# A change to a kernel

A Trainium2 kernel in raw Bass. Each change is traced through the code before it is run; then its result is given, and at the end why.

## The inputs

From the reference program:

~~~python
kernel_name = 'mk_decoder_postln_d1_seqx_r2_1d0daa'
~~~

The reference program's inputs, by name, type and shape:

~~~text
x: float32 [8, 224, 512]
ctx_768: float32 [8, 750, 384]
L0_attn_norm_w: float32 [512]
L0_attn_Wq: float32 [512, 1024]
L0_attn_Wkv: float32 [512, 2048]
L0_attn_Wo: float32 [1024, 512]
L0_attn_q_gamma: float32 [16, 64]
L0_attn_k_gamma: float32 [16, 64]
L0_xattn_Wq: float32 [512, 1024]
L0_xattn_Wk: float32 [384, 1024]
L0_xattn_Wv: float32 [384, 1024]
L0_xattn_Wo: float32 [1024, 512]
L0_xattn_bo: float32 [512]
L0_ffn_w_gate: float32 [2048, 512]
L0_ffn_w_up: float32 [2048, 512]
L0_ffn_w_down: float32 [512, 2048]
~~~

## The kernel

This version passes the check below. Parts that the changes do not touch are left out, as marked.

~~~python
from contextlib import ExitStack
import concourse.bass as bass
from concourse import mybir
ALU = mybir.AluOpType
ACT = mybir.ActivationFunctionType
AX = mybir.AxisListType
F32 = mybir.dt.float32
F32R = mybir.dt.float32r
I32 = mybir.dt.int32
BF16 = mybir.dt.bfloat16
P = 128
BANK = 512
# ... lines 13 to 17 left out
RSQRT_GUESS = float(0x5F3759DF)
RSQRT_LINKS = 11
# ... lines 20 to 26 left out
class Chain:
    def __init__(self, eng, sem, per_step):
        self.eng, self.sem, self.per, self.n = eng, sem, per_step, 0
    def step(self, at):
        self.at, self.n = at, 0
    def link(self, ins):
        self.n += 1
        ins.then_inc(self.sem, 1)
        self.eng.wait_ge(self.sem, self.at(self.per, self.n))
    def end(self):
        assert self.n == self.per, (self.n, self.per)
def counter(b, g, steps):
    return lambda per, k: b * per + (g * steps * per + k)
def f32(ap):
    return ap.bitcast(F32)
def make_identity(pool, ident, made):
    pool.memset(ident[:, :], 0.0).then_inc(made, 1)
    pool.wait_ge(made, 1)
    pool.affine_select(out=ident[:, :], in_=ident[:, :], compare_op=ALU.not_equal, fill=1.0, base=0,
                       pattern=[[-1, P]], channel_multiplier=1).then_inc(made, 1)
def self_attention(nc, x, norm_w, Wq, Wkv, Wo, q_gamma, k_gamma, acc, x1):
    B, N, DM = x.shape
    H, D = q_gamma.shape
    HG = H // GROUPS
    NP = HG // 2
    GC = HG * D
    KC = DM // P
    R = N // 2
    VP = 3 * D
    assert GC == BANK and D == HALF and R <= P
    with ExitStack() as ctx:
        def sb(name, shape, dt=F32):
            return ctx.enter_context(nc.sbuf_tensor("sa_" + name, shape, dt))
        def sem(name):
            return ctx.enter_context(nc.semaphore("sa_" + name))
        bank = [ctx.enter_context(nc.psum_tensor(f"sa_bank{i}", [P, BANK], F32)) for i in range(8)]
# ... lines 63 to 67 left out
        wnorm = sb("wnorm", [R, DM])
        gam = sb("gam", [P, 2, H])
        xin = sb("xin", [R, 2, DM])
        res = sb("res", [R, 2, DM])
        xn = sb("xn", [R, 2, DM])
        sq = sb("sq", [R, 2, DM])
# ... lines 74 to 78 left out
        newton = sb("newton", [R, 2 * HG])
# ... lines 80 to 96 left out
        y = sb("y", [R, 2, DM])
        stats = sb("stats", [R, 2, 6])
        mv = sb("mv", [R, 2, 2])
        rs = sb("rs", [R, 2])
# ... lines 101 to 110 left out
        plan = Banks([(u, i % 8) for i, u in enumerate(order)])
# ... lines 112 to 119 left out
        made = sem("made")
        consts = sem("consts")
# ... lines 122 to 143 left out
        y_done = sem("y_done")
        stored = sem("stored")
        y_free = sem("y_free")
        own = sem("own")
# ... lines 148 to 158 left out
        def _(sp):
            sp.dma_start(wnorm[:, :], norm_w.unsqueeze(0).to_broadcast([R, DM])).then_inc(consts, 16)
            for half in range(2):
                for t, gamma in enumerate((q_gamma, k_gamma)):
                    sp.dma_start(gam[HALF * half:HALF * half + D, t, :],
                                 gamma.rearrange("h d -> d h"),
                                 allow_slow_non_contiguous=True).then_inc(consts, 16)
            for g in range(GROUPS):
                c0 = g * GC
                blocks = [Wq[:, c0:c0 + GC], Wkv[:, c0:c0 + GC], Wkv[:, H * D + c0:H * D + c0 + GC], Wo[c0:c0 + GC, :]]
                for i, w in enumerate(blocks):
# ... lines 170 to 183 left out
        def _(pool):
            make_identity(pool, ident, made)
            pool.sem_inc(y_free, 1)
            pool.memset(zeros[:, :], 0.0).then_inc(made, 1)
            pool.wait_ge(made, 3)
            for t, value in ((v_hi, 1.0), (v_lo, 0.0)):
                pool.memset(t[:, :, :, D:2 * D].bitcast(F32), value).then_inc(pads, 1)
            for g in range(GROUPS):
                with pool.Fori(0, B) as b:
                    at = counter(b, g, B)
                    for p in range(NP):
# ... lines 195 to 197 left out
                        pool.tensor_tensor(o_hi[:, p, :], o32[:, p % 2, :], zeros[:, :], ALU.add).then_inc(o_hi_done, 1)
                        pool.wait_ge(o_hi_done, at(NP, p + 1))
                        pool.tensor_tensor(o_lo[:, p, :], o32[:, p % 2, :], f32(o_hi[:, p, :]), ALU.subtract).then_inc(o_split, 1)
                    for c in range(2):
                        pool.wait_ge(drained[slot[f"Y{c}"]], drained_count(f"Y{c}", at))
                    if g:
                        pool.wait_ge(y_done, b * 2 + 2)
# ... lines 205 to 210 left out
        def _(pe):
            pe.wait_ge(made, 2)
# ... lines 213 to 223 left out
            def project(at):
                for t in range(2):
                    pe.wait_ge(drained[slot[f"XT{t}"]], drained_count(f"XT{t}", at))
                for c in range(2):
                    for i, t in enumerate("QKV"):
# ... lines 229 to 231 left out
                        for n, (xs, ws, k) in enumerate(passes):
# ... lines 233 to 249 left out
            def scores(h, at):
# ... lines 251 to 254 left out
                for c in range(2):
                    for n, qs in enumerate((q_hi, q_lo)):
# ... lines 257 to 259 left out
            def values(h, at):
# ... lines 261 to 268 left out
                for n, (vs, pp, c) in enumerate(passes):
# ... lines 270 to 275 left out
            def project_out(at):
                pe.wait_ge(o_split, at(NP, NP))
                for c in range(2):
# ... lines 279 to 281 left out
                    for n, (os, ws, p) in enumerate(passes):
# ... lines 283 to 303 left out
        def _(act):
# ... lines 305 to 383 left out
        def _(dve):
            chain = Chain(dve, own, 3 * (1 + RSQRT_LINKS) + NP)
            ln_chain = Chain(dve, ln_own, 4 + RSQRT_LINKS)
            def norm_rows(at):
                dve.wait_ge(ss_done, at(2, 2))
                chain.link(dve.tensor_scalar(ms[:, :], ss[:, :], 1.0 / DM, RMS_EPS, ALU.mult, ALU.add))
                rsqrt(dve, chain, ms[:, :], rstd[:, :], newton[:, 0:2])
                for c in range(2):
                    dve.scalar_tensor_tensor(xn[:, c, :], xin[:, c, :], rstd[:, c:c + 1], wnorm[:, :],
                                             ALU.mult, ALU.mult).then_inc(xn_done, 1)
            def norm_heads(c, at):
                for i in range(2):
                    dve.wait_ge(sq_done, at(4, 2 * c + i + 1))
                    dve.tensor_reduce(ssq[:, i, :], sq[:, i, :].rearrange("r (h d) -> r h d", d=D), AX.X, ALU.add).then_inc(sq_used, 1)
                dve.wait_ge(sq_used, at(4, 2 * c + 2))
                sums_q = ssq[:, :, :].rearrange("r t h -> r (t h)")
                chain.link(dve.tensor_scalar(sums_q, sums_q, 1e-24, None, ALU.max))
                rsqrt(dve, chain, sums_q, rq[:, :, :].rearrange("r t h -> r (t h)"), newton[:, :])
                rows = ps(f"Q{c}")[0:R, :].rearrange("r (h d) -> r h d", d=D)
                dve.tensor_tensor(qr[:, c, :, :, :], rows.unsqueeze(2).to_broadcast([R, HG, 2, D]),
                                  rq[:, 0, :].unsqueeze(2).unsqueeze(3).to_broadcast([R, HG, 2, D]),
                                  ALU.mult).then_inc(drained[slot[f"Q{c}"]], 1)
                rows = ps(f"K{c}")[0:R, :].rearrange("r (h d) -> r h d", d=D)
                dve.tensor_tensor(kr[:, c, :].rearrange("r (h d) -> r h d", d=D), rows,
                                  rq[:, 1, :].unsqueeze(2).to_broadcast([R, HG, D]), ALU.mult).then_inc(drained[slot[f"K{c}"]], 1)
            def split_qk(p, at):
                u = f"TQ{p}"
                dve.wait_ge(t_hi_done, at(2 * HG, 4 * p + 2))
                for h in (2 * p, 2 * p + 1):
                    lo = dve.scalar_tensor_tensor(q_lo[:, h, :], ps(u)[:, (h % 2) * N:(h % 2) * N + N],
                                                  gam[:, 0, g * HG + h:g * HG + h + 1], f32(q_hi[:, h, :]), ALU.mult, ALU.subtract)
                lo.then_inc(drained[slot[u]], 1)
                u = f"TK{p}"
                for h in (2 * p, 2 * p + 1):
                    p0 = HALF * (h % 2)
                    dve.wait_ge(t_hi_done, at(2 * HG, 4 * p + h % 2 + 3))
                    lo = dve.scalar_tensor_tensor(k_st[HALF - p0:P - p0, h, :], ps(u)[p0:p0 + HALF, 0:N],
                                                  gam[p0:p0 + HALF, 1, g * HG + h:g * HG + h + 1], f32(k_st[p0:p0 + HALF, h, :]),
                                                  ALU.mult, ALU.subtract)
                lo.then_inc(drained[slot[u]], 1)
            def split_weights(h, at):
                dve.wait_ge(p_hi_done, at(HG, h + 1))
                dve.tensor_tensor(p_lo[:, h % 2, :], pr[:, h % 2, :], f32(p_hi[:, h % 2, :]), ALU.subtract).then_inc(p_split, 1)
            def normalise(p, at):
# ... lines 428 to 431 left out
                chain.link(dve.reciprocal(sums[:, p % 2, :], sums[:, p % 2, :]))
                dve.tensor_tensor(o32[0:HALF, p % 2, :], ps(u)[0:HALF, 0:N], sums[0:HALF, p % 2, :], ALU.mult)
                dve.tensor_tensor(o32[HALF:P, p % 2, :], ps(u)[HALF:P, N:2 * N], sums[HALF:P, p % 2, :],
                                  ALU.mult).then_inc(drained[slot[u]], 1)
            def finish(at):
                dve.wait_ge(res_in, at(16, 16))
                dve.wait_ge(y_free, at(1, 1))
                for c in range(2):
                    u = f"Y{c}"
                    dve.wait_ge(filled[slot[u]], filled_count(u, at))
                    dve.tensor_tensor(y[:, c, :], ps(u)[0:R, :], res[:, c, :], ALU.add).then_inc(drained[slot[u]], 1)
                if g:
                    for c in range(2):
                        dve.wait_ge(drained[slot[f"Y{c}"]], drained_count(f"Y{c}", at))
                    layernorm(dve, ln_chain, [y[:, 0, :], y[:, 1, :]], stats, mv, rs[:, :], newton[:, 0:2], y_done)
            for used in drained + [xn_done]:
                dve.sem_inc(used, 1)
            dve.wait_ge(consts, 16 * 5)
            dve.tensor_scalar(gam[:, :, :], gam[:, :, :], 1.0, float(D) ** 0.5, ALU.add, ALU.mult).then_inc(gam_ready, 1)
            dve.wait_ge(gam_ready, 1)
            for g in range(GROUPS):
                for i in range(4):
                    n = 4 * g + i
                    dve.wait_ge(w_hi_done, n + 1)
                    dve.tensor_tensor(w_lo[:, i], stage[:, n % 2], f32(w_hi[:, i]), ALU.subtract).then_inc(w_done, 1)
                with dve.Fori(0, B) as b:
                    at = counter(b, g, B)
                    chain.step(at)
                    ln_chain.step(counter(b, 0, B))
                    norm_rows(at)
                    for t in range(2):
                        u = f"XT{t}"
                        dve.wait_ge(xt_hi_done, at(2, t + 1))
                        dve.tensor_tensor(xt_lo[:, 2 * t:2 * t + 2, :], ps(u)[:, 0:2 * N].rearrange("p (k n) -> p k n", k=2),
                                          f32(xt_hi[:, 2 * t:2 * t + 2, :]), ALU.subtract).then_inc(drained[slot[u]], 1)
                    for c in range(2):
# ... lines 468 to 470 left out
                        dve.tensor_tensor(pair_view(v_lo, c), ps(u)[0:R, :].rearrange("r (p t d) -> r p t d", t=2, d=D),
                                          pair_view(v_hi, c).bitcast(F32), ALU.subtract).then_inc(drained[slot[u]], 1)
# ... lines 473 to 485 left out
                    chain.end()
                    if g:
                        ln_chain.end()
def cross_attention(nc, x1, ctx, Wq, Wk, Wv, Wo, bo, acc, x2):
    B, N, DM = x1.shape
    _, S, CD = ctx.shape
    H = Wq.shape[1] // HALF
    D = HALF
    HG = H // GROUPS
    NP = HG // 2
    GC = HG * D
    KC, CC = DM // P, CD // P
# ... lines 498 to 505 left out
    assert GC == BANK and R <= P and SH <= BANK and JC == 6 and SH % 2 == 0 and S % 2 == 0
    with ExitStack() as ctx_mem:
        def sb(name, shape, dt=F32):
            return ctx_mem.enter_context(nc.sbuf_tensor("ca_" + name, shape, dt))
        def sem(name):
            return ctx_mem.enter_context(nc.semaphore("ca_" + name))
        score_ps = {s: ctx_mem.enter_context(nc.psum_tensor(f"ca_ps_{s}", [P, 2 * BANK], F32)) for s in ("SA", "SB")}
        bank_ps = {s: ctx_mem.enter_context(nc.psum_tensor(f"ca_ps_{s}", [P, BANK], F32)) for s in ("T0", "T1", "T2", "O")}
# ... lines 514 to 518 left out
        w_hi = [sb(f"w_hi{i}", [P, k, GC], F32R) for i, k in enumerate(blocks_k)]
        w_lo = [sb(f"w_lo{i}", [P, k, GC], F32R) for i, k in enumerate(blocks_k)]
        bias = sb("bias", [R, DM])
        xin = sb("xin", [R, 2, DM])
        res = sb("res", [R, 2, DM])
        y = sb("y", [R, 2, DM])
# ... lines 525 to 541 left out
        stats = sb("stats", [R, 2, 6])
        mv = sb("mv", [R, 2, 2])
        rs = sb("rs", [R, 2])
        newton = sb("newton", [R, 2])
# ... lines 546 to 562 left out
        made = sem("made")
        consts = sem("consts")
# ... lines 565 to 581 left out
        y_done = sem("y_done")
        stored = sem("stored")
        y_free = sem("y_free")
        own = sem("own")
# ... lines 586 to 602 left out
        def two_halves(u, p0, n):
            v = ps(u)[p0:p0 + n, :]
            return bass.AP(ps(u), v.offset, [v.ap[0], (BANK + S // 2 - S1, 2), (1, S // 2)])
        def v_view(j, lo):
            v = v_st[:, j, :, :]
            first, step = (D, D) if lo else (0, 3 * D)
            return bass.AP(v_st, v.offset + first, [v.ap[0], (4 * D, NP), (step, 2), (1, D)])
# ... lines 610 to 612 left out
        def _(sp):
            sp.dma_start(bias[:, :], bo.unsqueeze(0).to_broadcast([R, DM])).then_inc(consts, 16)
            for g in range(GROUPS):
                c0 = g * GC
                for i, w in enumerate((Wq[:, c0:c0 + GC], Wk[:, c0:c0 + GC], Wv[:, c0:c0 + GC], Wo[c0:c0 + GC, :])):
# ... lines 618 to 634 left out
        def _(pool):
            make_identity(pool, ident, made)
            pool.sem_inc(y_free, 1)
            pool.memset(zeros[:, :], 0.0).then_inc(made, 1)
            pool.wait_ge(made, 3)
            for g in range(GROUPS):
                with pool.Fori(0, B) as b:
                    at = counter(b, g, B)
                    for p in range(NP):
# ... lines 644 to 647 left out
                        pool.tensor_tensor(o_hi[:, p, :], o32[:, p % 2, :], zeros[:, :], ALU.add).then_inc(o_hi_done, 1)
                        pool.wait_ge(o_hi_done, at(NP, p + 1))
                        pool.tensor_tensor(o_lo[:, p, :], o32[:, p % 2, :], f32(o_hi[:, p, :]), ALU.subtract).then_inc(o_split, 1)
                    pool.wait_ge(y_done, at(2, 2))
# ... lines 652 to 657 left out
        def _(pe):
            pe.wait_ge(made, 2)
            def transposes(at):
                pe.wait_ge(x_in, at(16, 16))
                pe.wait_ge(drained[slot["XT"]], free_count("XT", at))
                for k in range(KC):
                    for c in range(2):
                        col = BANK * (k // 2) + (k % 2) * N + c * R
# ... lines 666 to 668 left out
                for k in range(CC):
                    u = f"CT{k}"
                    pe.wait_ge(drained[slot[u]], free_count(u, at))
                    for j in range(JC):
                        n = J if j < JC - 1 else JL
                        col = BANK * (j // 3) + (j % 3) * J
# ... lines 675 to 678 left out
            def project_q(at):
                pe.wait_ge(drained[slot["XT"]], drained_count("XT", at))
                pe.wait_ge(drained[slot["Q"]], free_count("Q", at))
                for p in range(NP):
                    col = BANK * (p // 2) + (p % 2) * N
                    todo = passes(KC, w_hi[0], w_lo[0], xt_hi, xt_lo)
                    for n, (k, ws, xs) in enumerate(todo):
# ... lines 686 to 688 left out
            def project_k(p, at):
# ... lines 690 to 694 left out
                for half in range(2):
                    for n, (k, ws, cs) in enumerate(todo):
                        mm = pe.matmul(ps(u)[:, BANK * half:BANK * half + SH], ws[:, k, p * P:p * P + P],
                                       cs[:, k, half * S1:half * S1 + SH], start=(n == 0), stop=(n == len(todo) - 1))
                mm.then_inc(filled[slot[u]], 1)
            def project_v(j, at):
# ... lines 701 to 703 left out
                for n, (k, cs, ws) in enumerate(todo):
# ... lines 705 to 707 left out
            def scores(h, c, at):
# ... lines 709 to 712 left out
                for half in range(2):
                    for n, qs in enumerate((q_hi, q_lo)):
                        mm = pe.matmul(ps(u)[0:R, BANK * half:BANK * half + SH], qs[:, h, c * R:c * R + R],
                                       k_st[:, h, half * S1:half * S1 + SH], start=(n == 0), stop=(n == 1))
# ... lines 717 to 728 left out
            def values(h, at):
                u = f"O{h}"
                pe.wait_ge(drained[slot[u]], free_count(u, at))
                for j in range(JC):
                    if j % 2 == 0:
                        pe.wait_ge(drained[slot[f"T{h}.{j // 2}"]], drained_count(f"T{h}.{j // 2}", at))
                    for n, ws in enumerate((big_hi, big_lo)):
# ... lines 736 to 738 left out
            def project_out(at):
                pe.wait_ge(o_split, at(NP, NP))
                for c in range(2):
# ... lines 742 to 744 left out
                    for n, (p, os, ws) in enumerate(todo):
                        mm = pe.matmul(ps(u)[0:R, 0:DM], os[:, p, c * R:c * R + R], ws[:, p, :],
# ... lines 747 to 771 left out
        def _(act):
            def hi_parts(at):
# ... lines 774 to 776 left out
                for k in range(CC):
                    u = f"CT{k}"
                    act.wait_ge(filled[slot[u]], filled_count(u, at))
                    for half in range(2):
                        j0, j1 = 3 * J * half, (3 * J, S)[half]
                        act.activation(ct_hi[:, k, j0:j1], ps(u)[:, BANK * half:BANK * half + j1 - j0], ACT.Copy).then_inc(ct_hi_done, 1)
                act.wait_ge(filled[slot["Q"]], filled_count("Q", at))
                for odd in range(2):
                    src = ps("Q")[HALF * odd:HALF * odd + HALF, :].rearrange("p (a m) -> p a m", a=2)[:, :, 0:2 * N]
                    src = src.rearrange("p a (c i) -> p a c i", c=2)
                    for half in range(2):
                        act.activation(both_halves(q_hi, HALF * half, odd), src, ACT.Copy).then_inc(hi_done, 1)
# ... lines 789 to 844 left out
        def _(dve):
            ln_chain = Chain(dve, own, 4 + RSQRT_LINKS)
            def lo_parts(at):
                dve.wait_ge(xt_hi_done, at(1, 2))
                dve.tensor_tensor(xt_lo[:, :, :].rearrange("p (a c) n -> p a (c n)", a=2),
                                  ps("XT")[:, :].rearrange("p (a m) -> p a m", a=2)[:, :, 0:2 * N],
                                  f32(xt_hi[:, :, :]).rearrange("p (a c) n -> p a (c n)", a=2), ALU.subtract).then_inc(drained[slot["XT"]], 1)
                for k in range(CC):
                    u = f"CT{k}"
                    for half in range(2):
                        dve.wait_ge(ct_hi_done, at(2 * CC, 2 * k + half + 2))
                        j0, j1 = 3 * J * half, (3 * J, S)[half]
                        lo = dve.tensor_tensor(ct_lo[:, k, j0:j1], ps(u)[:, BANK * half:BANK * half + j1 - j0],
                                               f32(ct_hi[:, k, j0:j1]), ALU.subtract)
                    lo.then_inc(drained[slot[u]], 1)
                for odd in range(2):
# ... lines 861 to 864 left out
                    for half in range(2):
                        lo = dve.tensor_tensor(both_halves(q_lo, HALF * half, odd), src, f32(both_halves(q_hi, p0, odd)), ALU.subtract)
                lo.then_inc(drained[slot["Q"]], 1)
                for p in range(NP):
                    u = f"K{p}"
                    for odd in range(2):
                        p0 = HALF * odd
                        dve.wait_ge(hi_done, hi_count(u, 1 - odd, at))
                        lo = dve.tensor_tensor(k_st[HALF - p0:P - p0, 2 * p + odd, :].rearrange("p (a s) -> p a s", a=2),
                                               two_halves(u, p0, HALF),
                                               f32(k_st[p0:p0 + HALF, 2 * p + odd, :]).rearrange("p (a s) -> p a s", a=2), ALU.subtract)
                    lo.then_inc(drained[slot[u]], 1)
                for j in range(JC):
                    u = f"V{j}"
                    dve.wait_ge(hi_done, hi_count(u, 0, at))
                    src = ps(u)[0:J, :].rearrange("s (p t d) -> s p t d", t=2, d=D)
                    dve.tensor_tensor(v_view(j, True), src, f32(v_view(j, False)), ALU.subtract).then_inc(drained[slot[u]], 1)
            def maxima(h, c, at):
                u = f"S{h}.{c}"
                dve.wait_ge(filled[slot[u]], filled_count(u, at))
                both = ps(u)[0:R, :].rearrange("r (a m) -> r a m", a=2)[:, :, 0:SH]
                dve.tensor_reduce(nmax[:, h % 2, c:c + 1], both, AX.XY, ALU.max, negate=True).then_inc(max_done, 1)
            def normalise(h, at):
                for c in range(2):
                    dve.wait_ge(drained[slot[f"S{h}.{c}"]], drained_count(f"S{h}.{c}", at))
                    dve.reciprocal(rec[:, h % 2, c:c + 1], wsum[:, h % 2, c:c + 1]).then_inc(rec_done, 1)
                dve.wait_ge(rec_done, at(2 * HG, 2 * h + 1))
                dve.tensor_scalar(pr[:, h % 2, 0, :], pr[:, h % 2, 0, :], rec[:, h % 2, 0:1], None, ALU.mult).then_inc(norm_v, 1)
            def weights_lo(h, t, at):
                u = f"T{h}.{t}"
                dve.wait_ge(hi_done, hi_count(u, 0, at))
                dve.tensor_tensor(big_lo[0:J, h % 2, 2 * t:2 * t + 2, :], ps(u)[0:J, 0:2 * N].rearrange("s (j n) -> s j n", j=2),
                                  f32(big_hi[0:J, h % 2, 2 * t:2 * t + 2, :]), ALU.subtract).then_inc(drained[slot[u]], 1)
            def add_values(h, at):
                u = f"O{h}"
                dve.wait_ge(tmp_done, at(HG, h + 1))
                p, p0 = h // 2, HALF * (h % 2)
                if p >= 2 and h % 2 == 0:
                    dve.wait_ge(o_split, at(NP, p - 1))
                dve.tensor_tensor(o32[p0:p0 + HALF, p % 2, :], ps(u)[p0:p0 + HALF, 0:N], tmp[p0:p0 + HALF, h % 2, :],
                                  ALU.add).then_inc(drained[slot[u]], 1)
            def finish(at):
                dve.wait_ge(res_in, at(16, 16))
                dve.wait_ge(y_free, at(1, 1))
                for c in range(2):
                    u = f"Y{c}"
                    dve.wait_ge(filled[slot[u]], filled_count(u, at))
                    dve.tensor_tensor(y[:, c, :], ps(u)[0:R, 0:DM], res[:, c, :], ALU.add).then_inc(drained[slot[u]], 1)
                    dve.wait_ge(drained[slot[u]], drained_count(u, at))
                    if not g:
                        dve.tensor_tensor(y[:, c, :], y[:, c, :], bias[:, :], ALU.add).then_inc(y_done, 1)
                if g:
                    layernorm(dve, ln_chain, [y[:, 0, :], y[:, 1, :]], stats, mv, rs[:, :], newton[:, :], y_done)
            for used in drained.values():
                dve.sem_inc(used, 1)
            dve.wait_ge(consts, 16)
            for g in range(GROUPS):
                for i in range(4):
                    dve.wait_ge(w_hi_done, 4 * g + i + 1)
                    dve.scalar_tensor_tensor(w_lo[i][:, :, :], stage[:, 0:blocks_k[i], :], float(D) ** -0.5 if i == 0 else 1.0,
                                             f32(w_hi[i][:, :, :]), ALU.mult, ALU.subtract).then_inc(w_done, 1)
                with dve.Fori(0, B) as b:
                    at = counter(b, g, B)
                    ln_chain.step(counter(b, 0, B))
                    lo_parts(at)
                    maxima(0, 0, at)
                    maxima(0, 1, at)
                    for h in range(HG):
                        normalise(h, at)
                        if h + 1 < HG:
                            maxima(h + 1, 0, at)
                            maxima(h + 1, 1, at)
                        for t in range(3):
                            weights_lo(h, t, at)
                        if h:
                            add_values(h - 1, at)
                    add_values(HG - 1, at)
                    finish(at)
                    if g:
                        ln_chain.end()
def rsqrt(dve, chain, x, y, t):
    chain.link(dve.tensor_scalar(t.bitcast(I32), x.bitcast(I32), 1, None, ALU.logical_shift_right))
    chain.link(dve.tensor_scalar(y.bitcast(I32), t.bitcast(I32), -1.0, RSQRT_GUESS, ALU.mult, ALU.add))
    for _ in range(3):
# ... lines 949 to 955 stand in the diff
    for c in range(len(rows)):
# ... lines 957 to 962 stand in the diff
def feed_forward(nc, x2, w_gate, w_up, w_down, out):
    M, DM = x2.shape
    F = w_gate.shape[0]
    KC, FC, FB = DM // P, F // P, F // BANK
    T = M // P
    OC = DM // P
    assert M % P == 0 and DM == BANK and FB == 4 and KC == 4
    with ExitStack() as ctx:
        def sb(name, shape, dt=F32):
            return ctx.enter_context(nc.sbuf_tensor("ff_" + name, shape, dt))
        def sem(name):
            return ctx.enter_context(nc.semaphore("ff_" + name))
        gu_ps = [ctx.enter_context(nc.psum_tensor(f"ff_gu{i}", [P, BANK], F32)) for i in range(4)]
        xt_ps = ctx.enter_context(nc.psum_tensor("ff_xt_ps", [P, BANK], BF16))
        ht_ps = [ctx.enter_context(nc.psum_tensor(f"ff_ht_ps{i}", [P, BANK], BF16)) for i in range(2)]
        y_ps = ctx.enter_context(nc.psum_tensor("ff_y_ps", [P, BANK], F32))
        ident = sb("ident", [P, P])
        ident_b = sb("ident_b", [P, P], BF16)
        ones = sb("ones", [P, P])
        raw = sb("raw", [P, 2, KC * F])
        tern = sb("tern", [P, 2, KC * F], BF16)
        wt = [sb(f"wt{m}", [P, KC * F], BF16) for m in range(3)]
        part = sb("part", [P, 3, 2])
        mag = sb("mag", [P, KC * F // 2], BF16)
        wmean = sb("wmean", [P, 3])
        wscale = sb("wscale", [P, 3])
        xin = sb("xin", [P, DM])
        res = sb("res", [P, DM])
        amax = sb("amax", [P, 1])
        xscale = sb("xscale", [P, 1])
        x_unit = sb("x_unit", [P, 2])
        xr = sb("xr", [P, DM])
        xq = sb("xq", [P, DM], BF16)
# ... lines 996 to 1002 stand in the diff
        hqt = sb("hqt", [P, FC, P], BF16)
        y = sb("y", [P, DM])
        stats = sb("stats", [P, 1, 6])
# ... lines 1006 to 1011 stand in the diff
        total_done = sem("total_done")
        tern_done = sem("tern_done")
        wt_filled = [sem("wt_filled0"), sem("wt_filled1")]
        wt_copied = sem("wt_copied")
        x_in = sem("x_in")
        res_in = sem("res_in")
        xq_done = sem("xq_done")
        xt_filled = sem("xt_filled")
        xqt_done = sem("xqt_done")
        gate_filled = sem("gate_filled")
        up_filled = sem("up_filled")
        sg_done = sem("sg_done")
        h_done = sem("h_done")
        hq_done = sem("hq_done")
        ht_filled = sem("ht_filled")
        hqt_done = sem("hqt_done")
        y_filled = sem("y_filled")
        y_summed = sem("y_summed")
# ... lines 1030 to 1036 stand in the diff
        blocks_of = [(FC, KC), (FC, KC), (OC, FC)]
        block = ctx.enter_context(nc.Block())
        @block.sync
        def _(sp):
            for m in range(3):
                if m >= 2:
                    sp.wait_ge(tern_done, m - 1)
                rows = blocks_of[m][0]
                w = raw[:, m % 2, :].rearrange("p (t i) -> p t i", t=rows)
                for half in range(2):
                    of = slice(half * rows // 2, (half + 1) * rows // 2)
                    sp.dma_start(w[:, of, :], w_src[m][:, of, :]).then_inc(w_in[m % 2][half], 16)
            sp.dma_start(xin[:, :], x2[0:P, :]).then_inc(x_in, 16)
            with sp.Fori(0, T - 1) as t:
                sp.wait_ge(xq_done, t + 2)
                sp.dma_start(xin[:, :], x2[bass.ds(t * P + P, P), :]).then_inc(x_in, 16)
                sp.wait_ge(y_summed, t + 1)
                sp.dma_start(res[:, :], x2[bass.ts(t, P), :]).then_inc(res_in, 16)
            sp.wait_ge(y_summed, T)
            sp.dma_start(res[:, :], x2[M - P:M, :]).then_inc(res_in, 16)
        @block.gpsimd
        def _(pool):
# ... lines 1059 to 1067 stand in the diff
                pool.sem_inc(y_free, 1)
            pool.wait_ge(stored, 16 * T)
# ... lines 1070 to 1082 stand in the diff
                    for r0 in range(0, rows, 4):
                        if n >= 2:
                            pe.wait_ge(wt_copied, n - 1)
                        for r in range(r0, r0 + 4):
                            at = (r * cols + k) * P
                            mm = pe.transpose(ht_ps[n % 2][:, (r - r0) * P:(r - r0) * P + P], tern[:, m % 2, at:at + P], ident_b[:, :])
                        mm.then_inc(wt_filled[n % 2], 1)
                        n += 1
            pe.wait_ge(wt_copied, n)
            def transpose_x(t):
                pe.wait_ge(xq_done, t + 2)
                pe.wait_ge(xqt_done, t)
                for k in range(KC):
                    mm = pe.transpose(xt_ps[:, k * P:k * P + P], xq[:, k * P:k * P + P], ident_b[:, :])
                mm.then_inc(xt_filled, 1)
            def gate_up(t, first):
                pe.wait_ge(xqt_done, t + 1)
                for f in range(FB):
                    for m, (done, used) in enumerate(((gate_filled, sg_done), (up_filled, h_done))):
                        if not first or f >= 2:
                            pe.wait_ge(used, FB * t + f - 1)
                        for k in range(KC):
                            mm = pe.matmul(gu_ps[(2 * f + m) % 4][:, :], xqt[:, k, :], wt[m][:, k * F + f * BANK:k * F + f * BANK + BANK],
                                           start=(k == 0), stop=(k == KC - 1))
                        mm.then_inc(done, 1)
            def transpose_h(t, first):
                pe.wait_ge(hq_done, t + 1)
                for q in range(FB):
                    if not first or q >= 2:
                        pe.wait_ge(hqt_done, FB * t + q - 1)
                    for j in range(4 * q, 4 * q + 4):
                        mm = pe.transpose(ht_ps[q % 2][:, (j % 4) * P:(j % 4) * P + P], hq[:, j * P:j * P + P], ident_b[:, :])
                    mm.then_inc(ht_filled, 1)
            def down(t):
                pe.wait_ge(hqt_done, FB * t + FB)
                pe.wait_ge(y_summed, t + 1)
                for k in range(FC):
                    mm = pe.matmul(y_ps[:, :], hqt[:, k, :], wt[2][:, k * DM:k * DM + DM], start=(k == 0), stop=(k == FC - 1))
                mm.then_inc(y_filled, 1)
            transpose_x(0)
            gate_up(0, True)
            transpose_x(1)
            gate_up(1, False)
            transpose_h(0, True)
            down(0)
            with pe.Fori(2, T) as t:
                transpose_x(t)
                gate_up(t, False)
                transpose_h(t - 1, False)
                down(t - 1)
            transpose_h(T - 1, False)
            down(T - 1)
        @block.scalar
        def _(act):
            def magnitudes(m):
                for half in range(2):
                    act.wait_ge(w_in[m % 2][half], 16 * (m // 2 + 1))
                    if m or half:
                        act.wait_ge(part_done, 2 * m + half)
                    c0 = half * KC * F // 2
                    act.activation(mag[:, :], raw[:, m % 2, c0:c0 + KC * F // 2], ACT.Abs,
                                   accum_out=part[:, m, half:half + 1]).then_inc(part_done, 1)
            n = 0
            magnitudes(0)
            for m in range(3):
                if m + 1 < 3:
                    magnitudes(m + 1)
                rows, cols = blocks_of[m]
                for k in range(cols):
                    for r0 in range(0, rows, 4):
                        act.wait_ge(wt_filled[n % 2], n // 2 + 1)
                        at = (k * rows + r0) * P
                        act.activation(wt[m][:, at:at + BANK], ht_ps[n % 2][:, :], ACT.Copy).then_inc(wt_copied, 1)
                        n += 1
            def copy_x(t):
                act.wait_ge(xt_filled, t + 1)
                act.wait_ge(up_filled, FB * t)
                act.activation(xqt[:, :, :], xt_ps[:, :].rearrange("p (k n) -> p k n", k=KC), ACT.Copy).then_inc(xqt_done, 1)
            def silu(t, first):
                for f in range(FB):
                    act.wait_ge(gate_filled, FB * t + f + 1)
                    if not first or f >= 2:
                        act.wait_ge(h_done, FB * t + f - 1)
                    act.activation(sg[:, f % 2, :], gu_ps[(2 * f) % 4][:, :], ACT.Silu, scale=x_unit[:, 0:1]).then_inc(sg_done, 1)
            def copy_h(t):
                for q in range(FB):
                    act.wait_ge(ht_filled, FB * t + q + 1)
                    if q == 0:
                        act.wait_ge(y_filled, t + 1)
                    act.activation(hqt[:, 4 * q:4 * q + 4, :], ht_ps[q % 2][:, :].rearrange("p (k n) -> p k n", k=4),
                                   ACT.Copy).then_inc(hqt_done, 1)
            copy_x(0)
            silu(0, True)
            with act.Fori(1, T) as t:
                copy_x(t)
                silu(t, False)
                copy_h(t - 1)
            copy_h(T - 1)
        @block.vector
        def _(dve):
            for used in (xq_done, y_summed):
                dve.sem_inc(used, 1)
            prepared = Chain(dve, prep, 4)
            for m in range(3):
                prepared.step(lambda per, k: per * m + k)
                w = raw[:, m % 2, :]
                dve.wait_ge(total_done, m + 1)
                prepared.link(dve.tensor_scalar(wmean[:, m:m + 1], y_ps[:, m:m + 1], 1.0 / (DM * F), 1e-5, ALU.mult, ALU.max))
                prepared.link(dve.reciprocal(wscale[:, m:m + 1], wmean[:, m:m + 1]))
                prepared.link(dve.tensor_scalar(w, w, wscale[:, m:m + 1], 1.0, ALU.mult, ALU.min))
                prepared.link(dve.tensor_scalar(w, w, -1.0, ROUND, ALU.max, ALU.add))
                if m >= 2:
# ... lines 1195 to 1202 stand in the diff
                chain.link(dve.tensor_scalar(amax[:, :], amax[:, :], 1e-5, None, ALU.max))
                dve.tensor_scalar(x_unit[:, :], wmean[:, 0:2], amax[:, 0:1], 1.0 / 127.0, ALU.mult, ALU.mult)
                chain.link(dve.reciprocal(xscale[:, :], amax[:, :]))
                chain.link(dve.tensor_scalar(xscale[:, :], xscale[:, :], 127.0, None, ALU.mult))
                chain.link(dve.tensor_scalar(xr[:, :], xin[:, :], xscale[:, 0:1], ROUND, ALU.mult, ALU.add))
                dve.tensor_scalar(xq[:, :], xr[:, :], -ROUND, None, ALU.add).then_inc(xq_done, 1)
            def hidden(t, first):
                if not first:
                    dve.wait_ge(hq_done, t)
                for f in range(FB):
                    dve.wait_ge(sg_done, FB * t + f + 1)
# ... lines 1214 to 1226 stand in the diff
                dve.tensor_scalar(hq[:, :], h[:, :], -ROUND, None, ALU.add).then_inc(hq_done, 1)
            def finish(t, unit):
                dve.wait_ge(res_in, 16 * t + 16)
                dve.wait_ge(y_filled, t + 2)
# ... lines 1231 to 1237 stand in the diff
            quantise_x(0)
            hidden(0, True)
            quantise_x(1)
            quantise_h(0)
            with dve.Fori(1, T - 1) as t:
                chain.step(lambda per, k: t * per + X - LN + k)
                hidden(t, False)
                quantise_x(t + 1)
                quantise_h(t)
                finish(t - 1, 1)
                chain.end()
            chain.step(lambda per, k: (T - 1) * per + X - LN + k)
            hidden(T - 1, False)
            quantise_h(T - 1)
            finish(T - 2, 1)
            finish(T - 1, 0)
def decoder_layer(nc, x, ctx_768, norm_w, Wq, Wkv, Wo, q_gamma, k_gamma, xWq, xWk, xWv, xWo, bo, w_gate, w_up, w_down, out):
    def rows(name):
        return nc.dram_tensor(name, x.shape, F32, kind="Internal").ap()
    acc1, x1, acc2, x2 = rows("acc1"), rows("x1"), rows("acc2"), rows("x2")
    self_attention(nc, x, norm_w, Wq, Wkv, Wo, q_gamma, k_gamma, acc1, x1)
    cross_attention(nc, x1, ctx_768, xWq, xWk, xWv, xWo, bo, acc2, x2)
    feed_forward(nc, x2.rearrange("b n d -> (b n) d"), w_gate, w_up, w_down, out.rearrange("b n d -> (b n) d"))
_INS = ["x", "ctx_768", "L0_attn_norm_w", "L0_attn_Wq", "L0_attn_Wkv", "L0_attn_Wo", "L0_attn_q_gamma", "L0_attn_k_gamma",
        "L0_xattn_Wq", "L0_xattn_Wk", "L0_xattn_Wv", "L0_xattn_Wo", "L0_xattn_bo", "L0_ffn_w_gate", "L0_ffn_w_up", "L0_ffn_w_down"]
def kernel(**inputs):
    import numpy as _np
    import concourse.bacc as _bacc
    from concourse import mybir as _mybir
    from concourse.bass_utils import run_bass_kernel_spmd as _run
    nc = _bacc.Bacc("TRN2", target_bir_lowering=False, num_devices=1)
    arrays, args = {}, []
    for name in _INS:
        a = _np.ascontiguousarray(inputs[name])
        arrays[f"in_{name}_dram"] = a
        args.append(nc.dram_tensor(f"in_{name}_dram", a.shape, _mybir.dt.from_np(a.dtype), kind="ExternalInput").ap())
    shape = inputs["x"].shape
    args.append(nc.dram_tensor("out_dram", shape, _mybir.dt.float32, kind="ExternalOutput").ap())
    decoder_layer(nc, *args)
    r = _run(nc, [arrays], core_ids=[0])
    return r.results[0]["out_dram"]
~~~

## The check

Each version is built for the chip and then run in the instruction-level simulator with its race detector on. The run must end, and the outputs must be finite and agree with the reference within bounds. A version can fail by a data race, a semaphore race, a deadlock, NaN or inf, wrong values, a read of memory that it has not written, or a refusal by the build. The simulator fills memory that was never written with NaN and refuses most reads of bytes that still belong to an earlier tile.

## Change 1, to the kernel above

~~~diff
--- before.py
+++ after.py
@@ -949,7 +949,7 @@
         chain.link(dve.tensor_tensor(t, x, y, ALU.mult))
         chain.link(dve.scalar_tensor_tensor(t, t, -0.5, y, ALU.mult, ALU.mult))
         chain.link(dve.scalar_tensor_tensor(y, t, 1.5, y, ALU.add, ALU.mult))
-def layernorm(dve, chain, rows, stats, mv, rs, t, done):
+def row_statistics(dve, chain, rows, stats, mv, rs):
     for c, r in enumerate(rows):
         chain.link(dve.bn_stats(stats[:, c, :], r))
     dve.memset(rs, 0.0)
@@ -957,6 +957,8 @@
         last = dve.bn_aggr(mv[:, c, :], stats[:, c, :])
     chain.link(last)
     chain.link(dve.tensor_scalar(mv[:, :, 1], mv[:, :, 1], LN_EPS, None, ALU.add))
+def layernorm(dve, chain, rows, stats, mv, rs, t, done):
+    row_statistics(dve, chain, rows, stats, mv, rs)
     rsqrt(dve, chain, mv[:, :, 1], rs, t)
     for c, r in enumerate(rows):
         dve.tensor_scalar(r, r, mv[:, c, 0:1], rs[:, c:c + 1], ALU.subtract, ALU.mult).then_inc(done, 1)
@@ -996,7 +998,7 @@
         xqt = sb("xqt", [P, KC, P], BF16)
         sg = sb("sg", [P, 2, BANK])
         h = sb("h", [P, F])
-        hmax = sb("hmax", [P, 1])
+        hmax = sb("hmax", [P, 2])
         hscale = sb("hscale", [P, 1])
         h_unit = sb("h_unit", [P, 2])
         hq = sb("hq", [P, F], BF16)
@@ -1006,6 +1008,7 @@
         mv = sb("mv", [P, 1, 2])
         rs = sb("rs", [P, 1])
         newton = sb("newton", [P, 1])
+        consts = sb("consts", [P, 2])
         made = sem("made")
         w_in = [[sem(f"w_in{i}_{half}") for half in range(2)] for i in range(2)]
         part_done = sem("part_done")
@@ -1030,7 +1033,9 @@
         y_done = sem("y_done")
         stored = sem("stored")
         y_free = sem("y_free")
+        guess_done = sem("guess_done")
         own = sem("own")
+        rs_own = sem("rs_own")
         prep = sem("prep")
         w_src = [w_gate.rearrange("(t p) i -> p t i", p=P), w_up.rearrange("(t p) i -> p t i", p=P),
                  w_down.rearrange("(t p) i -> p t i", p=P)]
@@ -1059,9 +1064,23 @@
             make_identity(pool, ident, made)
             pool.sem_inc(y_free, 1)
             pool.memset(ones[:, :], 1.0).then_inc(made, 1)
-            pool.wait_ge(made, 3)
+            for i, value in enumerate((-0.5, 1.5)):
+                pool.memset(consts[:, i:i + 1], value).then_inc(made, 1)
+            pool.wait_ge(made, 5)
             pool.tensor_copy(ident_b[:, :], ident[:, :]).then_inc(made, 1)
+            chain = Chain(pool, rs_own, 3 * 5 + 1)
             with pool.Fori(0, T) as t:
+                chain.step(lambda per, k: t * per + k)
+                pool.wait_ge(guess_done, t + 1)
+                for _ in range(3):
+                    chain.link(pool.tensor_tensor(newton[:, :], mv[:, :, 1], rs[:, :], ALU.mult))
+                    chain.link(pool.tensor_tensor(newton[:, :], newton[:, :], rs[:, :], ALU.mult))
+                    chain.link(pool.tensor_tensor(newton[:, :], newton[:, :], consts[:, 0:1], ALU.mult))
+                    chain.link(pool.tensor_tensor(newton[:, :], newton[:, :], consts[:, 1:2], ALU.add))
+                    chain.link(pool.tensor_tensor(rs[:, :], rs[:, :], newton[:, :], ALU.mult))
+                chain.link(pool.tensor_tensor(y[:, :], y[:, :], mv[:, 0, 0:1].to_broadcast([P, DM]), ALU.subtract))
+                chain.end()
+                pool.tensor_tensor(y[:, :], y[:, :], rs[:, 0:1].to_broadcast([P, DM]), ALU.mult).then_inc(y_done, 1)
                 pool.wait_ge(y_done, t + 1)
                 pool.dma_start(out[bass.ts(t, P), :], y[:, :]).then_inc(stored, 16)
                 pool.wait_ge(stored, 16 * t + 16)
@@ -1070,13 +1089,17 @@
         @block.tensor
         def _(pe):
             pe.sem_inc(y_filled, 1)
-            pe.wait_ge(made, 4)
+            pe.wait_ge(made, 6)
             n = 0
-            for m in range(3):
+            def total(m):
                 pe.wait_ge(part_done, 2 * m + 2)
                 for half in range(2):
                     mm = pe.matmul(y_ps[:, m:m + 1], ones[:, :], part[:, m, half:half + 1], start=(half == 0), stop=(half == 1))
                 mm.then_inc(total_done, 1)
+            total(0)
+            for m in range(3):
+                if m + 1 < 3:
+                    total(m + 1)
                 pe.wait_ge(tern_done, m + 1)
                 rows, cols = blocks_of[m]
                 for k in range(cols):
@@ -1195,8 +1218,8 @@
                     dve.wait_ge(wt_copied, FC * KC // 4 * (m - 1))
                 dve.tensor_scalar(tern[:, m % 2, :], w, -ROUND, None, ALU.add).then_inc(tern_done, 1)
             X = 5
-            LN = 3 + RSQRT_LINKS
-            chain = Chain(dve, own, X + 5 + LN)
+            LN = 4
+            chain = Chain(dve, own, X + 2 + 4 + LN)
             def quantise_x(t):
                 dve.wait_ge(x_in, 16 * t + 16)
                 chain.link(dve.tensor_reduce(amax[:, :], xin[:, :], AX.X, ALU.max, apply_absolute_value=True))
@@ -1214,13 +1237,16 @@
                     dve.wait_ge(up_filled, FB * t + f + 1)
                     dve.scalar_tensor_tensor(h[:, f * BANK:f * BANK + BANK], gu_ps[(2 * f + 1) % 4][:, :], x_unit[:, 1:2],
                                              sg[:, f % 2, :], ALU.mult, ALU.mult).then_inc(h_done, 1)
+                    if f % 2:
+                        dve.wait_ge(h_done, FB * t + f + 1)
+                        c0 = (f - 1) * BANK
+                        most = dve.tensor_reduce(hmax[:, f // 2:f // 2 + 1], h[:, c0:c0 + 2 * BANK], AX.X, ALU.max, apply_absolute_value=True)
+                        chain.link(most)
             def quantise_h(t):
-                dve.wait_ge(h_done, FB * t + FB)
                 dve.tensor_copy(h_unit[:, 1:2], h_unit[:, 0:1])
-                chain.link(dve.tensor_reduce(hmax[:, :], h[:, :], AX.X, ALU.max, apply_absolute_value=True))
-                chain.link(dve.tensor_scalar(hmax[:, :], hmax[:, :], 1e-5, None, ALU.max))
+                chain.link(dve.scalar_tensor_tensor(hmax[:, 0:1], hmax[:, 0:1], 1e-5, hmax[:, 1:2], ALU.max, ALU.max))
                 dve.tensor_scalar(h_unit[:, 0:1], wmean[:, 2:3], hmax[:, 0:1], 1.0 / 127.0, ALU.mult, ALU.mult)
-                chain.link(dve.reciprocal(hscale[:, :], hmax[:, :]))
+                chain.link(dve.reciprocal(hscale[:, :], hmax[:, 0:1]))
                 chain.link(dve.tensor_scalar(hscale[:, :], hscale[:, :], 127.0, None, ALU.mult))
                 chain.link(dve.tensor_scalar(h[:, :], h[:, :], hscale[:, 0:1], ROUND, ALU.mult, ALU.add))
                 dve.wait_ge(ht_filled, FB * t)
@@ -1231,7 +1257,9 @@
                 dve.wait_ge(y_free, t + 1)
                 dve.scalar_tensor_tensor(y[:, :], y_ps[:, :], h_unit[:, unit:unit + 1], res[:, :], ALU.mult, ALU.add).then_inc(y_summed, 1)
                 dve.wait_ge(y_summed, t + 2)
-                layernorm(dve, chain, [y[:, :]], stats, mv, rs[:, 0:1], newton[:, 0:1], y_done)
+                row_statistics(dve, chain, [y[:, :]], stats, mv, rs[:, 0:1])
+                chain.link(dve.tensor_scalar(newton[:, :].bitcast(I32), mv[:, :, 1].bitcast(I32), 1, None, ALU.logical_shift_right))
+                dve.tensor_scalar(rs[:, :].bitcast(I32), newton[:, :].bitcast(I32), -1.0, RSQRT_GUESS, ALU.mult, ALU.add).then_inc(guess_done, 1)
             dve.memset(h_unit[:, :], 0.0).then_inc(prep, 1)
             dve.wait_ge(prep, 3 * 4 + 1)
             chain.step(lambda per, k: k)
~~~

### Trace

1. Hunks in order.
- `layernorm` is split: `row_statistics` plus the rest.
- `hmax` becomes [P, 2]; SBUF `consts` [P, 2] is new; semaphores `guess_done` and `rs_own` are new.
- Pool: two memsets of `consts`, `made` counts moved, Newton steps and normalisation of `y` placed before the store.
- PE: `made` wait is 6; `total(m)` now runs one matrix ahead, writing `y_ps[:, m]`.
- DVE: `LN = 4`, chain length changed; `hidden` takes partial maxima into `hmax`; `quantise_h` loses a wait and a reduce; `finish` stops at the guess in `rs` and signals `guess_done`.

2. Split of `layernorm`. The other two callers still issue two bn_stats, one linked bn_aggr, one add and 11 rsqrt links: 15 = `4 + RSQRT_LINKS`. Nothing moved for them.

3. DVE chain count. Length is 5 + 2 + 4 + 4 = 15. `hidden` links at f = 1 and 3 (2); `quantise_x` 5; `quantise_h` max, reciprocal, 127, scale (4); `finish` bn_stats, bn_aggr, add, shift (4). Sum 15, so `end()` holds. The prologue makes 5 + 2 + 5 + 4 = 16 links. At t = 1 the base is 15 + 5 - 4 = 16. At t = 2 it is 31 = 16 + 15. The tail base is 15(T-1) + 1 = 16 + 15(T-2). All agree.

4. Could `hmax` be stale or incomplete? At f = 1 the wait is `h_done >= 4t+2`, and c0 = 0 covers columns 0 to 1023. At f = 3 the wait is 4t+4, and c0 = 1024 covers the rest. The f = 3 wait replaces the one removed from `quantise_h`. Each reduce is linked, so both columns have landed before `scalar_tensor_tensor` forms max(max(hmax0, 1e-5), hmax1), the old value. Old readers of `hmax[:, 0:1]` precede linked instructions of the previous trip. `h` is overwritten only after `hq_done >= t` in `hidden`. Closed.

5. `h_unit`: the copy of column 0 to column 1 is followed by the linked max, then column 0 is written. The previous `finish` waited on `y_summed` after reading column 1, so the copy does not overtake that read. Closed.

6. Pool constants. `make_identity` gives `made` 2, ones gives 3, and the constants give 4 and 5. `wait_ge(made, 5)` precedes `ident_b`, which gives 6, and PE waits for 6. Both columns of `consts` are written before the Pool loop reads them.

7. Pool chain: three times five links plus the subtraction is 16 = `3 * 5 + 1`. Trip 0 waits reach 16, trip 1 begins at 17, and the last trip ends at 16T. The arithmetic is newton = x·r·r·(-0.5) + 1.5, r = r·newton, then (y - mean)·r. That equals the old result up to rounding. All operands are SBUF fp32 with [P, 1] or [P, 512] shapes, so the PSUM ban on Pool is not touched.

8. Does Pool share `y`, `mv`, `rs` or `newton` with DVE without order? DVE links the write of `mv` and the shift into `newton` before issuing the guess; `guess_done` fires on completion of the write to `rs`. Pool trip 0 waits for 1 and trip t for t+1. After the last multiply, `y_done` reaches t+1, the DMA is issued, `stored >= 16t+16` is met, and `y_free` rises to t+2. DVE `finish(t+1)` waits for exactly t+2 before writing `y` and later `mv`, `rs`, `newton`. `y_done` has one producer, one increment per trip. These sharings close.

9. PE run-ahead: could it deadlock? `total(0)` and `total(1)` need `part_done` 2 and 4; ACT does magnitudes 0 and 1 before any copy. `tern_done >= 1` follows from `total_done >= 1`. After the m = 0 transposes, `total(2)` needs `part_done` 6; ACT reaches magnitudes(2) after copying m = 0, and SP reloads `raw` slot 0 once `tern_done` is 1. DVE m = 2 then needs `total_done` 3 and the m = 0 copies. No cycle exists.

10. Bank use of the run-ahead. `y_ps` is [P, 512] fp32, 2048 bytes, one bank. PE writes `y_ps[:, m:m + 1]` on all four quadrants. DVE reads `y_ps[:, m:m + 1]` after `wait_ge(total_done, m + 1)`. In the old code `total(1)` came after `pe.wait_ge(tern_done, 1)`, hence after DVE's read of column 0. Now PE issues `total(0)` and then waits only for `part_done >= 4`. That comes from ACT reading `raw` slot 1 and says nothing about DVE.

11. Does some other line order DVE's read of column 0 against the write of column 1? ACT's magnitudes(1) waits on `w_in[1]` and `part_done`; SP loads m = 1 with no wait. None depends on DVE. The pair is unordered. For the next pair, `total(2)` follows `tern_done >= 1`, but DVE reads column 1 after that signal, waiting only for `total_done >= 2`. Nothing orders that read against `total(2)` either.

12. The bytes differ: column 0 at bytes 0 to 3, column 1 at 4 to 7. The Trainium skill's PSUM page says that a TensorE write and a VectorE read in the same bank and quadrant collide even at disjoint columns, and that a guard must go by bank and quadrant. The data would survive `start=True`, since only written-bits are cleared and each total is a closed group. The fault is therefore bank access, not an overwritten sum. In time, the ACT pass over 8192 elements likely separates the first pair, so only a check by ordering rather than by clock would see it.

13. The surrounding code respects such order: `split_qk` waits for both ACT reads of the TQ bank (`4 * p + 2`) before DVE reads its first column range, while TK, whose halves lie in different quadrants, waits per half.

14. Weighing: counts, values and Pool handoffs close. The open place is `y_ps`, where PE's next total and DVE's read of the current one are unordered in one bank on all quadrants. The forecast is a race report of the bank-conflict kind; the remaining doubt is whether the detector judges disjoint columns by bank.

Verdict before the run: it fails with a data race (chance of passing: 37 in 100).

### Result

The version failed with a data race.

~~~text
PsumBankConflict: PSUM bank conflict (core 0): PE WRITE(ff_y_ps) and the earlier DVE READ(ff_y_ps) both use PSUM bank 7, partitions 0-31, and nothing orders them: the earlier instruction is DVE instruction #3330 and engine PE is only synchronized with DVE instructions through #3329.
Prior Instruction I-5968 : DVE TensorScalarPtr wait:S[ff_total_done]>=1 out=[dt.float32@ff_wmean_set:[[3, 128], [1, 1]]] in=[dt.float32@ff_y_ps_set:[[512, 128], [1, 1]], 0.00000095367431640625, 0.00001] op0=AluOpType.mult reverse0=False op1=AluOpType.max reverse1=False apply_transpose=False is_tensor_scalar_addr=False is_scalar_tensor_tensor=False is_tensor_tensor_scan=False negate_second_output=False  update:S[ff_prep]++1
Current Instruction I-5239 :  PE Matmult wait:S[ff_part_done]>=4 out=[dt.float32@ff_y_ps_set+1:[[512, 128], [1, 1]]] in=[dt.float32@ff_part_set+2:[[6, 128], [1, 1]], dt.float32@ff_ones_set:[[128, 128], [1, 128]]] start_tensor_calc=True stop_tensor_calc=False tile_size=(128, 128) tile_position=(0, 0) 
~~~

## Trying a fix

Steps 10 to 12 found it: PE I-5239, gated only by `ff_part_done` >= 4, writes column 1 of bank 7 while nothing orders DVE I-5968's read of column 0 before it. That read increments `ff_prep`, so PE can wait for it; step 11's pair, `total(2)` against column 1, needs the same.

~~~diff
--- before.py
+++ after.py
@@ -1094,4 +1094,6 @@
             def total(m):
                 pe.wait_ge(part_done, 2 * m + 2)
+                if m:
+                    pe.wait_ge(prep, 4 * m - 3)
                 for half in range(2):
                     mm = pe.matmul(y_ps[:, m:m + 1], ones[:, :], part[:, m, half:half + 1], start=(half == 0), stop=(half == 1))
~~~

Link one of matrix m-1 raises `prep` to 4(m-1)+1 = 4m-3, so the waits are 1 and 5 and cover both reads. Later increments follow in the linked chain, so none races with them. `prep` 1 needs only `total(0)`; `prep` 5 needs `total(1)` and DVE's work on matrix 0, so no cycle appears, and the totals still run ahead of `tern_done`. The remaining risk is a hidden fault in Pool's new normalisation or the partial maxima. Chance of passing: 90 in 100.

The patched version passed the check.

The run confirms that the patched version passes; it was not run on a chip. The patch cures the fault: DVE's read of each earlier total is now ordered before PE's next write. It gives up the overlap of that read with PE's next total. "Later increments follow in the linked chain" is not exact: the last, on `dve.memset(h_unit[:, :], 0.0)`, is no link, though it follows link 12's wait. No run tested `total(2)`'s wait alone.

## Why change 1 failed

The rule that decides is the one on the Trainium skill's PSUM page: two engines' accesses are guarded by bank and quadrant, so disjoint columns do not help. Before the change `pe.wait_ge(tern_done, m + 1)` stood between one total and the next, and DVE increments `tern_done` only after it has read that total, so the read was ordered without a wait of its own.

On a chip the PSUM page says an actual overlap raises `PSUM_COLLISION` and can return wrong data. ACT's work may usually keep the accesses apart, but nothing ensures it; not run.

The trace in hindsight. The forecast was right, and steps 10 to 12 decided it. The result settles the doubt in step 14: the detector judges disjoint columns by bank. Step 12's "likely separates the first pair" is a timing guess that no run shows, and step 13's "both ACT reads" rests on left-out ACT lines. The second pair of step 11, `total(2)` against the read of column 1, is not in the message; the patched version orders it by waiting for `prep` 5.

To carry over. When a PE step is moved ahead of a wait on another engine's progress, list each PSUM bank it writes and check that every access of another engine to that bank and quadrant, read or write, is still ordered before or after it, even where the columns differ.
